# A change to a kernel

A Trainium2 kernel in raw Bass. Each change is traced through the code before it is run; then its result is given, and at the end why.

## The inputs

The reference program's inputs, by name, type and shape:

~~~text
L0_attn_x: float32 [4, 2048, 256]
L0_attn_W_in: float32 [256, 264]
L0_attn_b_in: float32 [264]
L0_attn_W_g: float32 [264, 8]
L0_attn_b_g: float32 [8]
L0_attn_W_out: float32 [264, 256]
L0_attn_b_out: float32 [256]
L0_ffn_wg: float32 [32, 256]
L0_ffn_w1: float32 [32, 256, 256]
L0_ffn_w2: float32 [32, 256, 256]
L0_ffn_w3: float32 [32, 256, 256]
L0_ffn_sw1: float32 [256, 256]
L0_ffn_sw2: float32 [256, 256]
L0_ffn_sw3: float32 [256, 256]
~~~

## The kernel

This version passes the check below. Parts that the changes do not touch are left out, as marked.

~~~python
import concourse.bass as bass
from concourse import mybir
from contextlib import ExitStack
F32 = mybir.dt.float32
F32R = mybir.dt.float32r
BF16 = mybir.dt.bfloat16
I32 = mybir.dt.int32
U32 = mybir.dt.uint32
ALU = mybir.AluOpType
ACT = mybir.ActivationFunctionType
X = mybir.AxisListType.X
P = 128
D = 256
KD = D // P
B, S = 4, 2048
N = B * S
TILES = N // P
GT = 4
GN = GT * P
GROUPS = N // GN
SD = 8
E = 32
EG = 8
KEEP_GROUPS = 4
# ... lines 25 to 31 stand in the diff
WCOL = D + 1
FAR = 65536.0
LSC = D + E
SLOTS = 4
A_PAIRS = N // PAIR
# ... lines 37 to 44 left out
def build(nc, x, w_in, b_in, w_g, b_g, w_out, b_out, wg, w1, w2, w3, sw1, sw2, sw3, out):
    ctx = ExitStack()
    with ctx:
        def sb(name, shape, dt=F32):
            return ctx.enter_context(nc.sbuf_tensor(name, shape, dt))
        def bank(name):
            return ctx.enter_context(nc.psum_tensor(name, [P, 512], F32))
        def sem(name):
            return ctx.enter_context(nc.semaphore(name))
        slot_rows = nc.dram_tensor("slot_rows", (E * STRIDE, ROW), F32).ap()
        y_dram = nc.dram_tensor("y_sum", (N, D), F32).ap()
# ... lines 56 to 59 left out
        w_hl = [sb(f"w_hl{n}", [P, 6, KD, D], F32R) for n in range(2)]
        raw = sb("raw", [P, 3, KD * D])
        rows = [sb(f"rows{n}", [P, GT, ROW]) for n in range(SLOTS)]
        xh = sb("xh", [P, KD, GN], F32R)
        xl = sb("xl", [P, KD, GN], F32R)
        act = sb("act", [P, KD * PAIR])
        acth = sb("acth", [P, KD * PAIR], F32R)
        actl = sb("actl", [P, KD * PAIR], F32R)
        yw = sb("yw", [P, 2, D])
# ... lines 69 to 75 left out
        before = sb("before", [P, P], BF16)
# ... lines 77 to 89 left out
        logits = sb("logits", [P, GT, E])
# ... lines 91 to 100 left out
        meta = sb("meta", [P, 4, 2, 1 + E])
        chosen = sb("chosen", [P, GT, E], BF16)
        sel_sum = sb("sel_sum", [P, GT])
        dest_top = sb("dest_top", [P, GT, 8])
# ... lines 105 to 122 stand in the diff
            at[0] += n
            return scratch[0:parts, at[0] - n:at[0]]
        s_win = carve(P, KD * (D + SD)).rearrange("p (k c) -> p k c", k=KD)
        s_wout = carve(P, KD * D).rearrange("p (k c) -> p k c", k=KD)
# ... lines 127 to 138 left out
        h1, h3, yb, gb = bank("h1"), bank("h3"), bank("yb"), bank("gb")
# ... lines 140 to 158 left out
        xt_ready = sem("xt_ready")
# ... lines 160 to 171 left out
        h3_ready = sem("h3_ready")
# ... lines 173 to 176 left out
        down_ready = sem("down_ready")
# ... lines 178 to 191 left out
        count_step = sem("count_step")
        counts_ready = sem("counts_ready")
        zero_ready = sem("zero_ready")
        raw_loaded = sem("raw_loaded")
# ... lines 196 to 205 stand in the diff
        silu_y = sem("silu_y")
        gated = sem("gated")
        out_ready = sem("out_ready")
        out_stored = [sem(f"out_stored{n}") for n in range(SLOTS)]
# ... lines 210 to 215 left out
        def y_buf(c):
            return rows[c % SLOTS][:, :, :].rearrange("p t c -> p (t c)")[:, 0:GT * D] \
                .rearrange("p (t c) -> p t c", t=GT)
        def is_zero(v):
            return isinstance(v, int) and v <= 0
        def group_loop(eng, body):
            turns = GROUPS // SLOTS - 1
            body(0, 0, 0)
            with eng.Fori(0, turns) as i:
                for n in range(1, SLOTS + 1):
                    body(i * SLOTS + n, i + n // SLOTS, n % SLOTS)
            for n in range(1, SLOTS):
                body(turns * SLOTS + n, turns, n)
# ... lines 229 to 234 left out
        def is_last(g):
            return isinstance(g, int) and g == GROUPS - 1
        def region(i):
            return slice(i * PAIR, i * PAIR + PAIR)
        def expert_loop(eng, section):
            section(0, 0, True)
            with eng.Fori(0, E // 2 - 1) as i:
# ... lines 242 to 253 stand in the diff
                if g >= SLOTS:
                    sp.wait_ge(x_loaded[g % SLOTS], 16 * (g // SLOTS))
                sp.dma_start(x_all[:, GT * g:GT * g + GT, :],
                             x_flat[GN * g:GN * g + GN, :].rearrange("(t p) c -> p t c", p=P)
# ... lines 258 to 262 left out
            sp.dma_start(s_wr, wg).then_inc(setup_loaded, 16)
# ... lines 264 to 269 left out
            with sp.Fori(0, A_PAIRS) as q:
                sp.wait_ge(z_ready, 2 * q + 2)
                sp.dma_start(y_dram[bass.ds(q * PAIR, PAIR), :].rearrange("(t p) c -> p t c", p=P),
                             yw[:, :, :]).then_inc(z_stored, 16)
            def load_raw(e):
                for n, w in enumerate((w1, w3, w2)):
# ... lines 276 to 285 stand in the diff
            load_raw(0)
            sp.wait_ge(counts_ready, 1)
            sp.wait_ge(zero_ready, 1)
# ... lines 289 to 327 stand in the diff
            for c in range(GROUPS):
                if c >= SLOTS:
                    sp.wait_ge(out_stored[c % SLOTS], 16 * (c // SLOTS))
                sp.dma_start(y_buf(c), y_dram[GN * c:GN * c + GN, :].rearrange("(t p) c -> p t c", p=P)
                             ).then_inc(y_loaded[c % SLOTS], 16)
            for n in range(SLOTS):
                sp.wait_ge(out_stored[n], 16 * (GROUPS // SLOTS))
        @block.gpsimd
        def _(pool):
            pool.memset(ident[:, :], 0.0).then_inc(consts_ready, 1)
            pool.memset(before[:, :], 0.0).then_inc(consts_ready, 1)
            pool.memset(ones[:, :], 1.0).then_inc(consts_ready, 1)
            pool.iota(first_row_f[:, :], [[STRIDE, E]], 0, 0, allow_small_or_imprecise_dtypes=True).then_inc(consts_ready, 1)
            pool.iota(row_limit[:, :], [[STRIDE, E]], CAP, 0, allow_small_or_imprecise_dtypes=True).then_inc(consts_ready, 1)
# ... lines 342 to 346 left out
            pool.affine_select(out=before[:, :], in_=before[:, :], compare_op=ALU.is_ge, fill=1.0, base=0,
# ... lines 348 to 355 left out
            slot_bound = pool.to_reg(E * STRIDE - 1)
            token_bound = pool.to_reg(N - 1)
            def hold(sm, value):
                pool.wait_ge(sm, value)
                pool.sem_inc(held, 1)
            for n in range(SLOTS):
                pool.dma_start(primer[0:1, :], wg[n:n + 1, 0:1]).then_inc(scattered[n], 16)
                pool.wait_ge(scattered[n], 16)
            def scatter(g, turn, slot):
                hold(dispatch_ready, g + 1)
                for t in range(GT):
                    for k in range(K):
                        ins = pool.indirect_dma_start(
                            slot_rows, bass.IndirectOffsetOnAxis(dest_idx[slot][:, t, k:k + 1], 0),
                            rows[slot][:, t, :], None, bounds_check=slot_bound, oob_is_err=False)
# ... lines 371 to 400 stand in the diff
                pool.dma_start(out_flat[GN * c:GN * c + GN, :].rearrange("(t p) c -> p t c", p=P), y_buf(c)
                               ).then_inc(out_stored[c % SLOTS], 16)
        @block.tensor
        def _(pe):
# ... lines 405 to 414 left out
            for k in range(KD):
                last = nc.tensor.transpose(h1[:, k * E:k * E + E], s_wr[:, k * P:k * P + P], ident[0:E, 0:E])
            last.then_inc(setup_pe, 1)
# ... lines 418 to 423 left out
            for m in range(KD):
                for j in range(KD):
                    mm(yb[:, m * SD:m * SD + SD], s_wint[:, j, m * P:m * P + P], s_wg[:, j, :], start=(j == 0), stop=False)
                mm(yb[:, m * SD:m * SD + SD], s_wint8[:, m * P:m * P + P], s_wg8, start=False, stop=True)
# ... lines 428 to 436 left out
            pe.wait_ge(wh_ready, 3)
            pe.wait_ge(wl_ready, 3)
            def transposes(rows_t):
                for k in range(KD):
                    for t in range(2):
                        last = nc.tensor.transpose(xt[:, k * PAIR + t * P:k * PAIR + t * P + P],
                                                   rows_t[:, t, k * P:k * P + P], ident[:, :])
                last.then_inc(xt_ready, 1)
            def up(p, wts, cols, between=None):
                pe.wait_ge(xh_ready, p + 1)
                pe.wait_ge(xl_ready, p + 1)
                for n, (dst, taken, made) in enumerate(((h1, silu_ready, h1_ready), (h3, act_ready, h3_ready))):
                    if not is_zero(p):
                        pe.wait_ge(taken, p)
                    for m in range(KD):
                        for k in range(KD):
                            out = dst[:, m * PAIR:m * PAIR + PAIR]
                            high = wts[:, 2 * n, k, m * P:m * P + P]
                            low = wts[:, 2 * n + 1, k, m * P:m * P + P]
                            mm(out, high, xh[:, k, cols], start=(k == 0), stop=False)
                            mm(out, low, xh[:, k, cols], start=False, stop=False)
                            ins = mm(out, high, xl[:, k, cols], start=False, stop=(k == KD - 1))
                    ins.then_inc(made, 1)
                    if n == 0 and between is not None:
                        between()
            def down(p, wts, taken):
                for sm, v in taken:
                    if not is_zero(v):
                        pe.wait_ge(sm, v)
                for t in range(2):
                    pe.wait_ge(acth_ready, 2 * p + t + 1)
                    pe.wait_ge(actl_ready, 2 * p + t + 1)
                    for k in range(KD):
                        c = k * PAIR + t * P
                        dst = yb[:, t * D:t * D + D]
                        mm(dst, acth[:, c:c + P], wts[:, 4, k, :], start=(k == 0), stop=False)
                        mm(dst, acth[:, c:c + P], wts[:, 5, k, :], start=False, stop=False)
                        ins = mm(dst, actl[:, c:c + P], wts[:, 4, k, :], start=False, stop=(k == KD - 1))
                ins.then_inc(down_ready, 1)
            def positions(g):
                pe.wait_ge(chosen_ready, g + 1)
                pe.wait_ge(seen_ready, g + 1)
                if not is_zero(g):
                    pe.wait_ge(pos_taken, g)
                for t in range(GT):
                    mm(pos[:, t, :], before[:, :], chosen[:, t, :], start=True, stop=False)
# ... lines 483 to 487 left out
            def s_and_logits(p, i):
                for t in range(2):
                    dst = ls[t]
                    if not is_zero(p):
                        pe.wait_ge(ls_taken, 2 * p - 1 + t)
                    cols = slice(i * PAIR + t * P, i * PAIR + t * P + P)
# ... lines 494 to 499 left out
                for t in range(2):
                    cols = slice(i * PAIR + t * P, i * PAIR + t * P + P)
                    mm(ls[t][:, 0:D], state_hl[:, cols], wo[:, :], start=False, stop=True).then_inc(ls_ready, 1)
            def transpose_tokens(p, i, slot):
                pe.wait_ge(xn_ready, 2 * p + 2)
                if not is_zero(p):
                    pe.wait_ge(xh_ready, p)
                    pe.wait_ge(xl_ready, p)
                transposes(rows[slot][:, 2 * i:2 * i + 2, :])
            def gate_inputs(p, i):
                pe.wait_ge(xh_ready, p + 1)
                pe.wait_ge(xl_ready, p + 1)
                if not is_zero(p):
# ... lines 513 to 515 left out
                for k in range(KD):
                    mm(gb[0:40, 0:PAIR], wgh[:, k, :], xh[:, k, cols], start=(k == 0), stop=False)
                    mm(gb[0:40, 0:PAIR], wgl[:, k, :], xh[:, k, cols], start=False, stop=False)
                    ins = mm(gb[0:40, 0:PAIR], wgh[:, k, :], xl[:, k, cols], start=False, stop=(k == KD - 1))
# ... lines 520 to 523 left out
            def group(g, turn, slot):
                for i in range(2):
# ... lines 526 to 529 left out
                    if not is_zero(p):
                        down(p - 1, w_hl[1], [(z_ready, 2 * p - 2)])
                    if has_next:
                        gate_inputs(p + 1, 1 - i)
                    if i == 1 and not is_zero(g):
                        positions(g - 1)
                    up(p, w_hl[1], region(i))
                    if has_next:
                        s_and_logits(p + 1, 1 - i)
            group_loop(pe, group)
            down(A_PAIRS - 1, w_hl[1], [(z_ready, 2 * A_PAIRS - 2)])
# ... lines 541 to 570 stand in the diff
            n_setup = [0]
            def done(ins):
                n_setup[0] += 1
                ins.then_inc(setup_act, 1)
            sc.wait_ge(setup_pe, 1)
            done(av(s_wint, xt[:, :].rearrange("p (j c) -> p j c", j=KD), ACT.Copy))
            done(av(wch[:, :, D:LSC], h1[:, 0:KD * E].rearrange("p (k e) -> p k e", k=KD), ACT.Copy))
            sc.wait_ge(dve_consts, DVE_CONSTS)
            done(av(wgh[:, :, 32:40], s_win[:, :, D:D + SD], ACT.Copy))
            done(av(wo[0:SD, :], s_wout8, ACT.Copy))
            done(av(wo[32:32 + SD, :], s_wout8, ACT.Copy))
            sc.wait_ge(setup_pe, 2)
            done(av(wch[:, :, 0:D], h3[:, :].rearrange("p (k c) -> p k c", k=KD), ACT.Copy))
            done(av(wgh[:, :, 0:SD], yb[:, 0:KD * SD].rearrange("p (k c) -> p k c", k=KD), ACT.Copy))
            done(av(wo[96:97, :], ls[0][0:1, 0:D], ACT.Copy))
            def split_high(wts, loads):
                sc.wait_ge(raw_loaded, loads)
                for n in range(3):
                    av(wts[:, 2 * n, :, :], raw_view(n), ACT.Copy).then_inc(wh_ready, 1)
            split_high(w_hl[1], 48)
            assert n_setup[0] == SETUP_ACT
            def norm_sd(chunk, cols=slice(None)):
                sc.wait_ge(var_ready, chunk + 1)
                av(sd[:, cols], sd[:, cols], ACT.Sqrt).then_inc(sd_ready, 1)
            def normalise(g, turn, slot, tiles):
                sc.wait_ge(norm_ready, norm_chunk(turn, slot))
                if not is_zero(turn):
                    sc.wait_ge(scattered[slot], turn * SCATTERS + 16)
                for t in tiles:
                    c = norm_column(slot) + t
                    av(rows[slot][:, t, 0:D], x_all[:, bass.ds(g * GT + t, 1), :].rearrange("p a c -> p (a c)"),
                       ACT.Identity, bias=shift[:, c:c + 1], scale=rstd[:, c:c + 1]).then_inc(xn_ready, 1)
            def exps(g):
                sc.wait_ge(centred, g + 1)
                av(ex[:, :, :], ex[:, :, :], ACT.Exp).then_inc(exp_ready, 1)
            def take_ls(p, i, g):
                for t in range(2):
                    n = 2 * p + t
                    sc.wait_ge(ls_ready, n + 1)
                    if i == 0 and t == 0 and not is_zero(g):
                        sc.wait_ge(centred, g)
                    av(s_all[:, bass.ds(n, 1), :].rearrange("p a c -> p (a c)"), ls[t][:, 0:D], ACT.Copy)
                    av(logits[:, 2 * i + t, :], ls[t][:, D:LSC], ACT.Copy).then_inc(ls_taken, 1)
            def xhigh(p, cols, wait=None):
                sc.wait_ge(xt_ready, p + 1)
                if wait is not None:
                    sc.wait_ge(*wait)
                av(xh[:, :, cols], xt[:, :].rearrange("p (k t) -> p k t", k=KD), ACT.Copy).then_inc(xh_ready, 1)
            def silu(p):
                sc.wait_ge(h1_ready, p + 1)
                if not is_zero(p):
                    sc.wait_ge(actl_ready, 2 * p)
                av(act[:, :], h1[:, :], ACT.Silu).then_inc(silu_ready, 1)
            def act_high(p):
                sc.wait_ge(act_ready, p + 1)
                if not is_zero(p):
                    sc.wait_ge(down_ready, p)
                for t in range(2):
                    av(tile_cols(acth, t), tile_cols(act, t), ACT.Copy).then_inc(acth_ready, 1)
            def take_z(p):
                sc.wait_ge(down_ready, p + 1)
                if not is_zero(p):
                    sc.wait_ge(z_stored, 16 * p)
                for t in range(2):
                    av(yw[:, t, :], yb[:, t * D:t * D + D], ACT.Copy).then_inc(z_ready, 1)
            def gates(p):
                sc.wait_ge(gb_ready, p + 1)
                if is_zero(p):
                    sc.wait_ge(wl_ready, 3)
                else:
                    sc.wait_ge(states_ready, p)
                av(gate, gb[0:SD, 0:PAIR], ACT.Tanh, bias=gate_bias[:, :], scale=0.5).then_inc(tanh_ready, 1)
                sc.wait_ge(tanh_ready, p + 1)
                av(omg, gate, ACT.Copy, bias=0.5, scale=-0.5).then_inc(omg_ready, 1)
                sc.wait_ge(omg_ready, p + 1)
                av(gate, gate, ACT.Copy, bias=0.5, scale=0.5).then_inc(gate_ready, 1)
            def states_high(p, i):
                sc.wait_ge(states_ready, p + 1)
                if not is_zero(p - 1):
                    sc.wait_ge(ls_ready, 2 * p - 2)
# ... lines 651 to 654 left out
            xhigh(0, region(0))
# ... lines 656 to 659 left out
            def group(g, turn, slot):
                for i in range(2):
                    p = g * 2 + i
                    has_next = i == 0 or not is_last(g)
                    if has_next:
                        xhigh(p + 1, region(1 - i), None if is_zero(p) else (h3_ready, p))
                    if i == 0 and not is_zero(g):
# ... lines 667 to 669 left out
                    if not is_zero(p):
                        take_z(p - 1)
                    silu(p)
# ... lines 673 to 676 left out
                    act_high(p)
                    if has_next:
                        take_ls(p + 1, 1 - i, g + i)
                    if i == 1 and slot == 0 and not is_zero(g):
                        norm_sd(turn + 1)
            group_loop(sc, group)
# ... lines 683 to 707 stand in the diff
                av(y_buf(c), y_buf(c), ACT.Silu).then_inc(silu_y, 1)
        @block.vector
        def _(ve):
            v = nc.vector
# ... lines 712 to 739 left out
            done(v.tensor_scalar(gate_bias[:, :], gb[0:SD, 0:1], s_bg, 0.5, ALU.add, ALU.mult))
            ve.wait_ge(setup_act, 8)
            done(v.tensor_tensor(wcl[:, :, 0:D], h3[:, :].rearrange("p (k c) -> p k c", k=KD),
                                 wch[:, :, 0:D].bitcast(F32), ALU.subtract))
            done(v.tensor_tensor(wgl[:, :, 0:SD], yb[:, 0:KD * SD].rearrange("p (k c) -> p k c", k=KD),
                                 wgh[:, :, 0:SD].bitcast(F32), ALU.subtract))
            done(v.tensor_tensor(bias_low.bitcast(F32R), ls[0][0:1, 0:D], wo[96:97, :].bitcast(F32), ALU.subtract))
            assert n_setup[0] == SETUP_DVE
            def split_low(wts, splits):
                ve.wait_ge(wh_ready, splits)
                for n in range(3):
                    v.tensor_tensor(wts[:, 2 * n + 1, :, :], raw_view(n), wts[:, 2 * n, :, :].bitcast(F32),
                                    ALU.subtract).then_inc(wl_ready, 1)
            split_low(w_hl[1], 3)
            def settled(sm, value):
                ve.wait_ge(sm, value)
                v.memset(pad[:, :], 0.0)
            def statistics(g, turn, slot):
                ve.wait_ge(x_loaded[slot], turn * 16 + 16)
                if not is_zero(g):
                    ve.wait_ge(mean_ready, g * GT)
                for t in range(GT):
                    tile = g * GT + t
                    if not isinstance(g, int):
                        tile = nc.s_assert_within(tile, 0, TILES - 1, skip_runtime_bounds_check_because=
                                                  "the last turn skips the groups behind the last one")
                    v.bn_stats(stats[:, t, :], x_all[:, bass.ds(tile, 1), :].rearrange("p a c -> p (a c)")
# ... lines 767 to 770 left out
            def variances(groups, cols=slice(None)):
                ve.wait_ge(mean_ready, groups * GT)
                v.tensor_scalar(sd[:, cols], mean_var[:, cols, 1], EPS_LN, None, ALU.add).then_inc(var_ready, 1)
            def scale_and_shift(chunk, groups, cols=slice(None)):
# ... lines 775 to 780 left out
                v.tensor_scalar(half_var[:, cols], mean_var[:, cols, 1], -0.5, -0.5 * EPS_LN, ALU.mult, ALU.add)
                link(v.reciprocal(rstd0[:, cols], sd[:, cols]))
                link(v.tensor_tensor(newton[:, cols], rstd0[:, cols], rstd0[:, cols], ALU.mult))
                link(v.tensor_tensor(newton[:, cols], newton[:, cols], half_var[:, cols], ALU.mult))
                if not is_zero(groups):
                    ve.wait_ge(xn_ready, groups * GT)
                link(v.scalar_tensor_tensor(rstd[:, cols], newton[:, cols], 1.5, rstd0[:, cols], ALU.add, ALU.mult))
                v.scalar_tensor_tensor(shift[:, cols], mean_var[:, cols, 0], -1.0, rstd[:, cols], ALU.mult, ALU.mult
                                       ).then_inc(norm_ready, 1)
            def statistics_ahead(g, turn, slot):
                ahead = (g + LEAD, turn + (slot + LEAD) // SLOTS, (slot + LEAD) % SLOTS)
                if isinstance(g, int):
                    return
                if slot in (3, 0):
                    with ve.If(turn < GROUPS // SLOTS - (2 if slot else 1)):
# ... lines 796 to 801 left out
            def xlow(p, cols, wait=None):
                ve.wait_ge(xh_ready, p + 1)
                if wait is not None:
                    ve.wait_ge(*wait)
                v.tensor_tensor(xl[:, :, cols], xt[:, :].rearrange("p (k t) -> p k t", k=KD),
                                xh[:, :, cols].bitcast(F32), ALU.subtract).then_inc(xl_ready, 1)
            def gate_act(p):
                ve.wait_ge(h3_ready, p + 1)
                ve.wait_ge(silu_ready, p + 1)
                v.tensor_tensor(act[:, :], act[:, :], h3[:, :], ALU.mult).then_inc(act_ready, 1)
            def act_low(p):
                if not is_zero(p):
                    ve.wait_ge(down_ready, p)
                for t in range(2):
                    ve.wait_ge(acth_ready, 2 * p + t + 1)
                    v.tensor_tensor(tile_cols(actl, t), tile_cols(act, t), tile_cols(acth, t).bitcast(F32),
                                    ALU.subtract).then_inc(actl_ready, 1)
            def recurrence(p, i, starts):
                ve.wait_ge(gate_ready, p + 1)
                v.scalar_tensor_tensor(omg, gb[32:32 + SD, 0:PAIR], b_in_state[:, :], omg, ALU.add, ALU.mult
                                       ).then_inc(gated_in, 1)
                if not is_zero(p):
                    ve.wait_ge(states_ready, p)
                    if not is_zero(p - 1):
# ... lines 826 to 828 left out
                before = GN - 1 if i == 0 else PAIR - 1
                v.tensor_tensor_scan(states[:, region(i)], gate, omg, 0.0 if starts else states[:, before:before + 1],
                                     ALU.mult, ALU.add).then_inc(states_ready, 1)
# ... lines 832 to 845 left out
            def route_centre(g):
# ... lines 847 to 849 left out
                route_link(g, v.reduce_max(top[:, :], logits[:, :, :], X))
                v.tensor_tensor(ex[:, :, :], logits[:, :, :], over(top[:, :].unsqueeze(2), [P, GT, E]), ALU.subtract
                                ).then_inc(centred, 1)
            def route_groups(g, slot):
# ... lines 854 to 862 left out
                v.tensor_copy(rows[slot][:, :, TOK], token[:, bass.ds(g * GT, GT)])
# ... lines 864 to 870 left out
            def route_experts(g):
                mark_best(g, g_marked, g_max, g_top)
                route_link(g, v.tensor_scalar(g_keep[:, :, :], g_marked[:, :, 0:EG], MARK, -4.0, ALU.is_lt, ALU.mult))
                route_unlinked(g, v.tensor_tensor(masked[:, :, 0:E].rearrange("p t (g e) -> p t g e", g=EG),
                                                  ex[:, :, :].rearrange("p t (g e) -> p t g e", g=EG),
                                                  over(g_keep[:, :, :].unsqueeze(3), [P, GT, EG, E // EG]), ALU.add))
# ... lines 877 to 883 left out
            def route_weights(g, slot):
                ve.wait_ge(chosen_ready, g + 1)
                route_link(g, v.tensor_tensor(sel[:, :, :], ex[:, :, :], chosen[:, :, :], ALU.mult))
                route_link(g, v.reduce_sum(sel_sum[:, :], sel[:, :, :], X))
                route_link(g, v.scalar_tensor_tensor(sel_sum[:, :], total[:, :], EPS_W, sel_sum[:, :], ALU.mult, ALU.add))
                route_link(g, v.reciprocal(sel_sum[:, :], sel_sum[:, :]))
                v.tensor_tensor(rows[slot][:, :, WCOL:ROW], sel[:, :, :],
                                over(sel_sum[:, :].unsqueeze(2), [P, GT, E]), ALU.mult).then_inc(route_step, 1)
                step[0] += 1
            def route_place(g):
# ... lines 894 to 896 left out
                v.scalar_tensor_tensor(dest[:, :, :], dest[:, :, :], FAR, pos, ALU.mult, ALU.add).then_inc(pos_taken, 1)
# ... lines 898 to 900 left out
                route_unlinked(g, v.scalar_tensor_tensor(dest[:, :, :], dest[:, :, :], 1.0, chosen[:, :, :],
                                                         ALU.add, ALU.mult))
            def route_send(g, slot):
# ... lines 904 to 908 left out
                v.tensor_scalar(dest_idx[slot][:, :, :], dest_top[:, :, 0:K], -1.0, None, ALU.add
                                ).then_inc(dispatch_ready, 1)
                v.tensor_tensor(seen[:, :], seen[:, :], seen_new[:, :], ALU.add).then_inc(seen_ready, 1)
# ... lines 912 to 920 left out
            xlow(0, region(0))
            recurrence(0, 0, True)
            states_low(0, 0)
            def group(g, turn, slot):
                before_slot = (slot - 1) % SLOTS
                for i in range(2):
                    p = g * 2 + i
                    has_next = i == 0 or not is_last(g)
                    if has_next:
                        xlow(p + 1, region(1 - i), None if is_zero(p) else (h3_ready, p))
                    if i == 0:
                        if slot == 1:
                            scale_and_shift(turn + 1, g + 1)
                        if not is_zero(g):
                            route_groups(g - 1, before_slot)
                    elif not is_zero(g):
                        statistics_ahead(g, turn, slot)
                        route_weights(g - 1, before_slot)
                    if has_next:
                        recurrence(p + 1, 1 - i, i == 1 and slot == SLOTS - 1)
                    if not is_zero(g):
# ... lines 942 to 947 left out
                    gate_act(p)
                    if i == 1:
                        if not is_zero(g):
                            route_send(g - 1, before_slot)
                        route_centre(g)
                    act_low(p)
                    if i == 0 and not is_zero(g):
# ... lines 955 to 964 left out
            v.memset(rows[1][:, 0:2, 0:TOK], 0.0)
            v.memset(rows[1][:, 0:2, WCOL:ROW], 0.0)
            v.memset(rows[1][:, 0:2, TOK:TOK + 1], FAR).then_inc(zero_ready, 1)
            ve.wait_ge(cnt_ready, 1)
            steps = [0]
            def count_link(ins):
                steps[0] += 1
# ... lines 972 to 1024 stand in the diff
                ve.wait_ge(gated, c + 1)
                v.tensor_tensor(y_buf(c), y_buf(c), x_all[:, GT * c:GT * c + GT, :], ALU.add).then_inc(out_ready, 1)
SETUP_ACT = 8
# ... lines 1028 to 1045 left out
~~~

## The check

Each version is built for the chip and then run in the instruction-level simulator with its race detector on. The run must end, and the outputs must be finite and agree with the reference within bounds. A version can fail by a data race, a semaphore race, a deadlock, NaN or inf, wrong values, a read of memory that it has not written, or a refusal by the build. The simulator fills memory that was never written with NaN and refuses most reads of bytes that still belong to an earlier tile.

## Change 1, to the kernel above

~~~diff
--- before.py
+++ after.py
@@ -25,7 +25,7 @@
 K = 4
 CAP = int(1.25 * N * K / E)
 PAIR = 2 * P
-PAIRS_MAX = CAP // PAIR
+PAIRS = CAP // PAIR - 1
 STRIDE = CAP + PAIR
 ROW = D + 1 + E
 TOK = D
@@ -105,18 +105,21 @@
         dest_idx = [sb(f"dest_idx{n}", [P, GT, K], U32) for n in range(SLOTS)]
         seen_new = sb("seen_new", [P, E])
         seen = sb("seen", [P, E], BF16)
-        n_pairs = sb("n_pairs", [1, E], I32)
+        has_fifth = sb("has_fifth", [1, E], I32)
+        n_zeros = sb("n_zeros", [1, E], I32)
         n_rows = sb("n_rows", [1, E], I32)
-        y_idx = sb("y_idx", [P, 2], U32)
+        y_idx = sb("y_idx", [P, 3, 2], U32)
         pad = sb("pad", [P, 1])
         primer = sb("primer", [2, 1])
         gate, omg, states = raw[0:SD, 0, 0:PAIR], raw[0:SD, 1, 0:PAIR], raw[0:SD, 2, :]
         half_var, rstd0, newton = (raw[:, 0, PAIR + n * SLOTS * GT:PAIR + (n + 1) * SLOTS * GT] for n in range(3))
         sel = raw[:, 0, 2 * PAIR - GT * E:].rearrange("p (t e) -> p t e", t=GT)
         dest = raw[:, 1, PAIR:PAIR + GT * E].rearrange("p (t e) -> p t e", t=GT)
-        counts, n_pairs_f, n_tmp = (logits[:, n, :] for n in range(3))
+        counts, n_zeros_f, n_tmp = (logits[:, n, :] for n in range(3))
         zero_rows = rows[1][:, 0:2, :]
-        row_in = rows[0]
+        row_in = [rows[0][:, 0:2, :], rows[0][:, 2:4, :], rows[2][:, 0:2, :]]
+        y_out = [yw[:, :, :]] + [rows[3][:, :, :].rearrange("p t c -> p (t c)")[:, n * 2 * D:(n + 1) * 2 * D]
+                                 .rearrange("p (t c) -> p t c", t=2) for n in range(2)]
         scratch = s_all[:, :, :].rearrange("p t c -> p (t c)")
         at = [0]
         def carve(parts, n):
@@ -196,10 +199,10 @@
         wh_ready = sem("wh_ready")
         wl_ready = sem("wl_ready")
         zeros_stored = sem("zeros_stored")
-        row_loaded = sem("row_loaded")
+        row_loaded = [sem(f"row_loaded{n}") for n in range(3)]
         meta_taken = sem("meta_taken")
         y_ready = sem("y_ready")
-        added = [sem(f"added{n}") for n in range(2)]
+        added = [sem(f"added{n}") for n in range(3)]
         held = sem("held")
         sums_done = sem("sums_done")
         y_loaded = [sem(f"y_loaded{n}") for n in range(SLOTS)]
@@ -242,12 +245,34 @@
                 section(i * 2 + 1, 1, False)
                 section(i * 2 + 2, 0, False)
             section(E - 1, 1, False)
-        def pair_loop(eng, e, first, inner):
-            n = eng.value_load(n_pairs[0:1, bass.ds(e, 1)], min_val=1, max_val=PAIRS_MAX)
-            first()
-            with eng.If(n > 1):
-                with eng.Fori(1, n) as _:
-                    inner()
+        def row_buffer(slot):
+            return 2 if slot == PAIRS else slot % 2
+        def row_fills(e, slot):
+            return 2 * e + slot // 2 + 1 + slot % 2
+        def y_buffer(slot):
+            return 2 if slot == PAIRS else (slot + 1) % 2
+        def y_uses(e, slot):
+            return 2 * e + slot // 2 - (slot + 1) % 2
+        class PairCounter:
+            def __init__(self, eng, name):
+                self.eng, self.pairs, self.fifths = eng, eng.alloc_register(name + "_pair"), \
+                    eng.alloc_register(name + "_fifth")
+                eng.reg_mov(self.pairs, 0)
+                eng.reg_mov(self.fifths, 0)
+            def now(self):
+                return self.eng.snap(self.pairs)
+            def fifths_now(self):
+                return self.eng.snap(self.fifths)
+            def next(self, slot):
+                self.eng.reg_add(self.pairs, self.pairs, 1)
+                if slot == PAIRS:
+                    self.eng.reg_add(self.fifths, self.fifths, 1)
+        def slots(eng, e, body):
+            fifth = eng.value_load(has_fifth[0:1, bass.ds(e, 1)], min_val=0, max_val=1)
+            for slot in range(PAIRS):
+                body(slot)
+            with eng.If(fifth > 0):
+                body(PAIRS)
         @block.sync
         def _(sp):
             def load_x(g):
@@ -276,10 +301,18 @@
                     sp.dma_start(raw_view(n),
                                  w[bass.ds(e, 1), :, :].rearrange("a (k p) n -> p (a k) n", p=P)
                                  ).then_inc(raw_loaded, 16)
+            zeros = sp.alloc_register("sp_zeros")
+            sp.reg_mov(zeros, 0)
             def store_zeros(e):
                 n = sp.value_load(n_rows[0:1, bass.ds(e, 1)], min_val=0, max_val=CAP)
-                sp.dma_start(slot_rows[bass.ds(e * STRIDE + n, PAIR), :].rearrange("(t p) c -> p t c", p=P),
-                             zero_rows).then_inc(zeros_stored, 16)
+                stores = sp.value_load(n_zeros[0:1, bass.ds(e, 1)], min_val=1, max_val=PAIRS)
+                with sp.Fori(0, stores) as j:
+                    row = nc.s_assert_within(e * STRIDE + n + j * PAIR, 0, E * STRIDE - PAIR,
+                                             skip_runtime_bounds_check_because="the last store starts before the "
+                                             "fifth pair, or there is one store, behind at most CAP rows")
+                    sp.dma_start(slot_rows[bass.ds(row, PAIR), :].rearrange("(t p) c -> p t c", p=P),
+                                 zero_rows).then_inc(zeros_stored, 16)
+                    sp.reg_add(zeros, zeros, 16)
             sp.wait_ge(state_low, A_PAIRS)
             sp.wait_ge(state_high2, A_PAIRS)
             sp.wait_ge(dispatch_ready, GROUPS)
@@ -289,39 +322,43 @@
             store_zeros(0)
             for n in range(SLOTS):
                 sp.wait_ge(scattered[n], 16 + SCATTERS * (GROUPS // SLOTS))
-            sp.wait_ge(zeros_stored, 16)
-            pair = sp.alloc_register("sp_pair")
-            sp.reg_mov(pair, 1)
-            def copy_rows(e, j):
-                sp.dma_start(row_in[:, 0:2, :],
-                             slot_rows[bass.ds(e * STRIDE + j * PAIR, PAIR), :].rearrange("(t p) c -> p t c", p=P)
-                             ).then_inc(row_loaded, 16)
-            def load_rows(e, j):
-                q = sp.snap(pair)
-                sp.wait_ge(xt_ready, q + A_PAIRS)
-                sp.wait_ge(meta_taken, q)
-                copy_rows(e, j)
-                sp.reg_add(pair, pair, 1)
-            def section(e, following):
-                n = sp.value_load(n_pairs[0:1, bass.ds(e, 1)], min_val=1, max_val=PAIRS_MAX)
-                if following:
+            count = PairCounter(sp, "sp")
+            def load_rows(e, j, buf, started=2):
+                if started >= 2:
+                    q = count.now()
+                    sp.wait_ge(xt_ready, q + A_PAIRS - 1)
+                    sp.wait_ge(meta_taken, q - 1)
+                sp.dma_start(row_in[buf], slot_rows[bass.ds(e * STRIDE + j * PAIR, PAIR), :]
+                             .rearrange("(t p) c -> p t c", p=P)).then_inc(row_loaded[buf], 16)
+                count.next(0)
+            def section(e, first, last):
+                fifth = sp.value_load(has_fifth[0:1, bass.ds(e, 1)], min_val=0, max_val=1)
+                load_rows(e, 1, row_buffer(0), 1 if first else 2)
+                if not last:
                     sp.wait_ge(wh_ready, e * 3 + 6)
                     sp.wait_ge(wl_ready, e * 3 + 6)
                     load_raw(e + 1)
                     store_zeros(e + 1)
-                with sp.If(n > 1):
-                    with sp.Fori(1, n) as j:
-                        load_rows(e, j)
-                if following:
-                    sp.wait_ge(zeros_stored, e * 16 + 32)
-                    load_rows(e + 1, 0)
-                else:
-                    load_rows(0, 0)
-            copy_rows(0, 0)
-            with sp.Fori(0, E - 1) as e:
-                section(e, True)
-            section(E - 1, False)
-            q = sp.snap(pair)
+                load_rows(e, 2, row_buffer(1))
+                load_rows(e, 3, row_buffer(2))
+                def next_first(slot):
+                    if last:
+                        load_rows(0, 0, row_buffer(slot))
+                    else:
+                        sp.wait_ge(zeros_stored, sp.snap(zeros))
+                        load_rows(e + 1, 0, row_buffer(slot))
+                with sp.If(fifth > 0):
+                    load_rows(e, 4, row_buffer(3))
+                    next_first(4)
+                with sp.If(fifth < 1):
+                    next_first(3)
+            sp.wait_ge(zeros_stored, sp.snap(zeros))
+            load_rows(0, 0, 1, 0)
+            section(0, True, False)
+            with sp.Fori(1, E - 1) as e:
+                section(e, False, False)
+            section(E - 1, False, True)
+            q = count.now()
             sp.wait_ge(xt_ready, q + A_PAIRS)
             sp.wait_ge(meta_taken, q)
             sp.wait_ge(sums_done, 1)
@@ -371,30 +408,32 @@
                         ins.then_inc(scattered[slot], 16)
             group_loop(pool, scatter)
             pool.wait_ge(z_stored, 16 * A_PAIRS)
-            for t in range(2):
-                pool.dma_start(primer[t:t + 1, :], wg[t:t + 1, 0:1]).then_inc(added[t], 16)
-            pair = pool.alloc_register("pool_pair")
-            pool.reg_mov(pair, 0)
-            def add_pair(p):
+            pool.dma_start(primer[0:1, :], wg[0:1, 0:1]).then_inc(added[2], 16)
+            count = PairCounter(pool, "pool")
+            def add_pair(slot):
+                p = count.now()
+                buf = y_buffer(slot)
                 for t in range(2):
-                    hold(y_ready, 2 * p + t + 3)
+                    hold(y_ready, 2 * p + t + 1)
                     pool.indirect_dma_start(
-                        y_dram, bass.IndirectOffsetOnAxis(y_idx[:, t:t + 1], 0), yw[:, t, :], None,
-                        bounds_check=token_bound, oob_is_err=False, compute_op=ALU.add).then_inc(added[t], 16)
-                pool.reg_add(pair, pair, 1)
-            def section(e, slot, is_first):
-                def first():
-                    p = pool.snap(pair)
-                    if not is_first:
-                        for t in range(2):
-                            pool.wait_ge(added[t], p * 16 + 16)
-                    add_pair(p)
-                pair_loop(pool, e, first, lambda: add_pair(pool.snap(pair)))
+                        y_dram, bass.IndirectOffsetOnAxis(y_idx[:, buf, t:t + 1], 0), y_out[buf][:, t, :], None,
+                        bounds_check=token_bound, oob_is_err=False, compute_op=ALU.add).then_inc(added[buf], 16)
+                count.next(slot)
+            def all_added(e):
+                for slot in (0, 1):
+                    pool.wait_ge(added[y_buffer(slot)], 32 * (y_uses(e, slot) + (slot == 0)))
+                pool.wait_ge(added[2], 32 * count.fifths_now() + 16)
+            def section(e, w_slot, is_first):
+                def body(slot):
+                    if not (is_first and slot == 0):
+                        add_pair(slot)
+                    if slot == 0 and not is_first:
+                        all_added(e)
+                slots(pool, e, body)
             pool.wait_ge(counts_ready, 1)
             expert_loop(pool, section)
-            p = pool.snap(pair)
-            for t in range(2):
-                pool.wait_ge(added[t], p * 16 + 16)
+            add_pair(0)
+            all_added(E)
             pool.sem_inc(sums_done, 1)
             for c in range(GROUPS):
                 pool.wait_ge(out_ready, c + 1)
@@ -541,30 +580,33 @@
             positions(GROUPS - 1)
             pe.wait_ge(seen_ready, GROUPS + 1)
             mm(cnt, ones[:, :], seen[:, :], start=True, stop=True).then_inc(cnt_ready, 1)
-            pair = pe.alloc_register("pe_pair")
-            pe.reg_mov(pair, 0)
-            def look_ahead(q):
-                pe.wait_ge(row_loaded, q * 16 + 16)
+            count = PairCounter(pe, "pe")
+            def look_ahead(q, buf, fills):
+                pe.wait_ge(row_loaded[buf], fills * 16)
                 pe.wait_ge(xh_ready, q + A_PAIRS)
                 pe.wait_ge(xl_ready, q + A_PAIRS)
-                transposes(row_in)
+                transposes(row_in[buf])
             def down_before(q, wts):
                 down(q + (A_PAIRS - 1), wts, [(y_ready, q * 2)])
-            look_ahead(0)
+            look_ahead(0, 1, 1)
             pe.wait_ge(z_ready, 2 * A_PAIRS)
             pe.wait_ge(counts_ready, 1)
-            def section(e, slot, is_first):
-                def one_pair(before_slot):
-                    q = pe.snap(pair)
-                    up(q + A_PAIRS, w_hl[slot], bass.ds((q % 2) * PAIR, PAIR), lambda: look_ahead(q + 1))
-                    if before_slot is not None:
-                        down_before(q, w_hl[before_slot])
-                    pe.reg_add(pair, pair, 1)
+            def section(e, w_slot, is_first):
+                def body(slot):
+                    q = count.now()
+                    fills = count.fifths_now() + 1 if slot == PAIRS else row_fills(e, slot)
+                    up(q + A_PAIRS, w_hl[w_slot], bass.ds((q % 2) * PAIR, PAIR),
+                       lambda: look_ahead(q + 1, row_buffer(slot), fills))
+                    if slot > 0:
+                        down_before(q, w_hl[w_slot])
+                    elif not is_first:
+                        down_before(q, w_hl[1 - w_slot])
+                    count.next(slot)
                 pe.wait_ge(wh_ready, e * 3 + 6)
                 pe.wait_ge(wl_ready, e * 3 + 6)
-                pair_loop(pe, e, lambda: one_pair(None if is_first else 1 - slot), lambda: one_pair(slot))
+                slots(pe, e, body)
             expert_loop(pe, section)
-            down_before(pe.snap(pair), w_hl[1])
+            down_before(count.now(), w_hl[1])
         @block.scalar
         def _(sc):
             av = nc.scalar.activation
@@ -683,25 +725,21 @@
             exps(GROUPS - 1)
             take_z(A_PAIRS - 1)
             split_high(w_hl[0], 96)
-            pair = sc.alloc_register("act_pair")
-            sc.reg_mov(pair, 0)
+            count = PairCounter(sc, "act")
             xhigh(A_PAIRS, region(0), (h3_ready, A_PAIRS - 1))
             sc.wait_ge(counts_ready, 1)
-            def one_pair():
-                q = sc.snap(pair)
-                p = q + A_PAIRS
-                silu(p)
-                xhigh(p + 1, bass.ds(((q + 1) % 2) * PAIR, PAIR), (h3_ready, p))
-                act_high(p)
-                sc.reg_add(pair, pair, 1)
-            def section(e, slot, is_first):
-                def first():
-                    p = sc.snap(pair) + A_PAIRS
-                    one_pair()
-                    if not (isinstance(e, int) and e == E - 1):
+            def section(e, w_slot, is_first):
+                def body(slot):
+                    q = count.now()
+                    p = q + A_PAIRS
+                    silu(p)
+                    xhigh(p + 1, bass.ds(((q + 1) % 2) * PAIR, PAIR), (h3_ready, p))
+                    act_high(p)
+                    if slot == 0 and not (isinstance(e, int) and e == E - 1):
                         sc.wait_ge(down_ready, p)
-                        split_high(w_hl[1 - slot], e * 48 + 144)
-                pair_loop(sc, e, first, one_pair)
+                        split_high(w_hl[1 - w_slot], e * 48 + 144)
+                    count.next(slot)
+                slots(sc, e, body)
             expert_loop(sc, section)
             for c in range(GROUPS):
                 sc.wait_ge(y_loaded[c % SLOTS], 16 * (c // SLOTS) + 16)
@@ -972,53 +1010,53 @@
                 ins.then_inc(count_step, 1)
                 ve.wait_ge(count_step, steps[0])
             count_link(v.tensor_scalar(counts, cnt, float(CAP), None, ALU.min))
-            count_link(v.tensor_scalar(n_pairs_f, counts, float(PAIR), 1.0, ALU.is_gt, ALU.add))
-            for m in range(2, PAIRS_MAX):
-                count_link(v.tensor_scalar(n_tmp, counts, float(PAIR * m), None, ALU.is_gt))
-                count_link(v.tensor_tensor(n_pairs_f, n_pairs_f, n_tmp, ALU.add))
+            count_link(v.tensor_scalar(n_zeros_f, counts, float(PAIR), 1.0, ALU.is_lt, ALU.add))
+            for m in range(2, PAIRS):
+                count_link(v.tensor_scalar(n_tmp, counts, float(PAIR * m), None, ALU.is_lt))
+                count_link(v.tensor_tensor(n_zeros_f, n_zeros_f, n_tmp, ALU.add))
             count_link(v.tensor_copy(n_rows[:, :], counts[0:1, :]))
-            v.tensor_copy(n_pairs[:, :], n_pairs_f[0:1, :]).then_inc(counts_ready, 1)
+            count_link(v.tensor_copy(n_zeros[:, :], n_zeros_f[0:1, :]))
+            v.tensor_scalar(has_fifth[:, :], counts[0:1, :], float(PAIR * PAIRS), None, ALU.is_gt
+                            ).then_inc(counts_ready, 1)
             split_low(w_hl[0], 6)
-            pair = ve.alloc_register("dve_pair")
-            ve.reg_mov(pair, 0)
-            def take_meta(q):
-                ve.wait_ge(row_loaded, q * 16 + 16)
+            count = PairCounter(ve, "dve")
+            def take_meta(q, buf, fills):
+                ve.wait_ge(row_loaded[buf], fills * 16)
                 v.tensor_copy(meta[:, bass.ds(q % 4, 1), :, :].rearrange("p a t c -> p (a t) c"),
-                              row_in[:, 0:2, TOK:ROW]).then_inc(meta_taken, 1)
-            def take_y_before(q, e):
+                              row_in[buf][:, :, TOK:ROW]).then_inc(meta_taken, 1)
+            def take_y_before(q, e, buf, uses):
                 ve.wait_ge(meta_taken, q)
                 ve.wait_ge(down_ready, q + A_PAIRS)
+                if not is_zero(uses):
+                    ve.wait_ge(added[buf], uses)
                 for t in range(2):
-                    ve.wait_ge(added[t], q * 16)
                     m = meta[:, bass.ds((q + 3) % 4, 1), t, :].rearrange("p a c -> p (a c)")
-                    v.tensor_copy(y_idx[:, t:t + 1], m[:, 0:1])
-                    v.tensor_scalar(yw[:, t, :], yb[:, t * D:t * D + D], m[:, bass.ds(e + 1, 1)], None, ALU.mult
-                                    ).then_inc(y_ready, 1)
+                    v.tensor_copy(y_idx[:, buf, t:t + 1], m[:, 0:1])
+                    v.tensor_scalar(y_out[buf][:, t, :], yb[:, t * D:t * D + D], m[:, bass.ds(e + 1, 1)], None,
+                                    ALU.mult).then_inc(y_ready, 1)
             ve.wait_ge(z_stored, 16 * A_PAIRS)
-            v.memset(pad[:, :], 0.0).then_inc(y_ready, 2)
-            take_meta(0)
+            take_meta(0, 1, 1)
             xlow(A_PAIRS, region(0), (h3_ready, A_PAIRS - 1))
             ve.wait_ge(counts_ready, 1)
-            def one_pair(e_before):
-                q = ve.snap(pair)
-                p = q + A_PAIRS
-                take_meta(q + 1)
-                xlow(p + 1, bass.ds(((q + 1) % 2) * PAIR, PAIR), (h3_ready, p))
-                gate_act(p)
-                if e_before is not None:
-                    take_y_before(q, e_before)
-                act_low(p)
-                ve.reg_add(pair, pair, 1)
-            def section(e, slot, is_first):
-                def first():
-                    p = ve.snap(pair) + A_PAIRS
-                    one_pair(None if is_first else e - 1)
-                    if not (isinstance(e, int) and e == E - 1):
+            def section(e, w_slot, is_first):
+                def body(slot):
+                    q = count.now()
+                    p = q + A_PAIRS
+                    fifths = count.fifths_now()
+                    take_meta(q + 1, row_buffer(slot), fifths + 1 if slot == PAIRS else row_fills(e, slot))
+                    xlow(p + 1, bass.ds(((q + 1) % 2) * PAIR, PAIR), (h3_ready, p))
+                    gate_act(p)
+                    if not (is_first and slot == 0):
+                        take_y_before(q, e - 1 if slot == 0 else e, y_buffer(slot),
+                                      fifths * 32 + 16 if slot == PAIRS else y_uses(e, slot) * 32)
+                    act_low(p)
+                    if slot == 0 and not (isinstance(e, int) and e == E - 1):
                         ve.wait_ge(down_ready, p)
-                        split_low(w_hl[1 - slot], e * 3 + 9)
-                pair_loop(ve, e, first, lambda: one_pair(e))
+                        split_low(w_hl[1 - w_slot], e * 3 + 9)
+                    count.next(slot)
+                slots(ve, e, body)
             expert_loop(ve, section)
-            take_y_before(ve.snap(pair), E - 1)
+            take_y_before(count.now(), E - 1, y_buffer(0), y_uses(E, 0) * 32)
             for c in range(GROUPS):
                 ve.wait_ge(silu_y, c + 1)
                 v.tensor_tensor(y_buf(c), y_buf(c), s_all[:, GT * c:GT * c + GT, :], ALU.mult).then_inc(gated, 1)
~~~

### Trace

1. The diff in order.
   - Constants: `PAIRS = CAP // PAIR - 1` replaces `PAIRS_MAX`. CAP = 1280 and PAIR = 256, so PAIRS = 4. STRIDE = 1536 and A_PAIRS = 32.
   - Buffers: `has_fifth`, `n_zeros`, `y_idx` [P,3,2]; three `row_in` views in rows[0] and rows[2]; three `y_out` views, being yw and two in rows[3].
   - Semaphores: `row_loaded` becomes three, `added` becomes three.
   - Helpers: `row_buffer`, `row_fills`, `y_buffer`, `y_uses`, `PairCounter`, `slots`.
   - sync: `store_zeros` loops and counts in a register; row loads run two ahead.
   - gpsimd: one primer on `added[2]`; `hold` values go from `2*p+t+3` to `2*p+t+1`; `all_added`.
   - tensor: `look_ahead` takes a buffer and fill count; `down_before` is unaltered.
   - scalar: same steps inside `slots`.
   - vector: new counts; `take_meta` and `take_y_before` per buffer; the memset that raised `y_ready` by 2 is removed.

2. Do the zero rows reach the end of the pairs that are now always read? `n_zeros` = 1 + (c<256) + (c<512) + (c<768).
   - c = 100 gives 4 stores, rows 100 to 1123, past 1024.
   - c = 256 gives 3 stores, up to 1024 exactly.
   - c = 1000 gives 1 store, up to 1256.
   - c = 1100 sets `has_fifth` (above 1024), and one store reaches 1356, past 1280.
   - c = 1280 gives rows 1280 to 1535, inside the stride.

   Coverage holds.

3. Does `zeros_stored` cover every store? `sp.reg_add(zeros, zeros, 16)` follows each `then_inc(zeros_stored, 16)`, and the wait takes `sp.snap(zeros)`, the full total. No partial sum of several DMAs can pass, so this closes.

4. Row buffers. The first load is `load_rows(0, 0, 1, 0)`, buffer 1, count 0 to 1. Then pair 1 goes to buffer 0 with no wait, count 2. Pair 2 goes to buffer 1 with q = 2: `xt_ready` >= 33 and `meta_taken` >= 1, which is pair 0 transposed and its meta copied. Pair 3 goes to buffer 0 with q = 3: `xt_ready` >= 34, pair 1. Without a fifth pair the next first row pair takes buffer 1; with one, pair 4 takes buffer 1 and the next first takes buffer 2. No reuse comes closer than two pairs, so the waits cover it.

5. Fill counts. `row_fills(0, slot)` for slots 0 to 3 is 1, 2, 2, 3 in buffers 0, 1, 0, 1. Buffer 1 has one earlier fill from the initial load, so 2 and 3 are right. e = 1, slot 0 gives 3 in buffer 0, after two fills in section 0. e = 31, slot 3 gives 62 + 1 + 1 + 1 = 65, in line with 1 + 2*32. Buffer 2 uses `fifths_now() + 1`, with the register raised only after the body. These counts agree.

6. Are rows[0] and rows[3] free? sync waits for all `scattered` totals before the first row load. The first DVE write into rows[3] would follow `take_meta`, which waits on a row load issued after those waits. The views end at column 1024 of 4 * 289 = 1156. The scatter reads are ordered first.

7. Output buffers. `y_uses(0, 2)` = 0 for buffer 1, `y_uses(1, 0)` = 1, `y_uses(1, 2)` = 2. For buffer 0, slots 1 and 3 give 0 and 1, then 2 at e = 1. Each use has two DMAs of 16, and the waits ask for multiples of 32, all earlier uses in full. Buffer 2 asks `fifths * 32 + 16`, with 16 from the primer. The Trainium skill's page "DMA: Bandwidth & Descriptors" warns that a shared semaphore may be filled by a later DMA; here no later use is issued before the full total is seen, so it does not bite.

8. `y_ready` from zero. The old base came from `v.memset(pad[:, :], 0.0).then_inc(y_ready, 2)`, now removed. The printed increments left are the two in `take_y_before`, one per t. The old gpsimd wait of 3 for its first tile matched 2 + 1, so no left-out line adds to it. The new wait `hold(y_ready, 2 * p + t + 1)` asks 1 and 2 for p = 0, matching the new base. Does the tensor queue's wait also match?

9. That wait is `down(q + (A_PAIRS - 1), wts, [(y_ready, q * 2)])`. By hand:
   - Section 0, slot 0: q = 0, `up(32)`, look-ahead, no down because `is_first`; `count.next` makes the count 1.
   - Section 0, slot 1: q = 1, `up(33)`, then `down_before(1, w_hl[0])`. `is_zero(v)` is false for a register value, so the queue executes `pe.wait_ge(y_ready, 2)`.

   Before the change the memset had supplied that 2. Now two tiles must already have been scaled by the DVE.

10. Can the DVE deliver them? Its first `take_y_before` runs at section 0, slot 1 with q = 1, and begins with `ve.wait_ge(meta_taken, 1)` and `ve.wait_ge(down_ready, 33)`. `down_ready` rises once per `down`: 32 times for pairs 0 to 31 of the first phase, the last being `down(A_PAIRS - 1, ...)`. The 33rd increment is at the end of the very `down` that stands behind `pe.wait_ge(y_ready, 2)`. Nobody else raises either semaphore in the printed code.

11. Could another route supply it? ACT in slot 0 waits `down_ready` >= p = 32, which is met. In slot 1 it runs silu(33), then `act_high(33)`, which needs `down_ready` >= 33 and stalls as well. gpsimd holds at `y_ready` >= 1. sync soon stalls on `xt_ready`. The cycle is tensor on `y_ready` 2, vector on `down_ready` 33.

12. Does it depend on data or schedule? Slots 0 to 3 run for every expert without a branch, so slot 1 of expert 0 is always entered. At general q the wait 2q asks for pair q-1's result, while only 2(q-1) increments can exist before that pair's down.

13. Remaining places, briefly. `all_added(1)` asks buffer 1 for 32 * (1 + 1) = 64: slot 2 of section 0 and the add just issued, correct. `meta` holds four pairs, and reading slot (q+3)%4 while writing (q+1)%4 is disjoint. Operands are legal: the DVE reads the yb bank and writes SBUF, and gpsimd touches no PSUM.

14. Weighing: the row, zero and addition counters close. The tensor queue's threshold kept a base of 2 that the vector queue no longer gives. This stops every schedule at the first down of the expert phase, before any race over the new output buffers could arise. A stop with all queues waiting is the forecast.

Verdict before the run: it deadlocks (chance of passing: 3 in 100).

### Result

The version deadlocked.

~~~text
DeadlockException: Deadlock detected!
simulate(): machine quiescent with 7 timeline(s) still parked — deadlock:
  Core 0: DVE waits for PE, PE waits for DVE.
  The program has branches, so an instruction said to be still to come may never run.
  Core 0: DVE is stuck at I-10364 (FusedRegOps, just before kernel.py:1034): down_ready (Sem137) is 32 and must be >= 33. PE I-3056 (Matmult, kernel.py:513) would add 1, but comes 15 instructions after I-10092, where PE is stuck; 19 more instructions would add to it.
  Core 0: PE is stuck at I-10092 (FusedRegOps, just before kernel.py:511): y_ready (Sem166) is 0 and must be >= 2. DVE I-8140 (TensorScalarPtr, kernel.py:1035) would add 1, but comes 3 instructions after I-10364, where DVE is stuck; 39 more instructions would add to it.
  Core 0: SP is stuck at I-304 (RegisterAlu, just before kernel.py:331): xt_ready (Sem119) is 35 and must be >= 36. PE I-3103 (Matmult, kernel.py:481) would add 1, but comes 39 instructions after I-10092, where PE is stuck; 17 more instructions would add to it.
  Core 0: PL is stuck at I-804 (EventSemaphore, just before kernel.py:418): y_ready (Sem166) is 0 and must be >= 1. DVE I-8140 (TensorScalarPtr, kernel.py:1035) would add 1, but comes 3 instructions after I-10364, where DVE is stuck; 39 more instructions would add to it.
  Core 0: ACT is stuck at I-5849 (Activation, kernel.py:671): down_ready (Sem137) is 32 and must be >= 33. PE I-3056 (Matmult, kernel.py:513) would add 1, but comes 15 instructions after I-10092, where PE is stuck; 19 more instructions would add to it.
~~~

## Trying a fix

Steps 9 to 11 found it: PE holds at `y_ready` 0 of 2, DVE at `down_ready` 32 of 33. The `down` at count q reuses `yb` after pair q-2, so it may ask only 2q - 2. `hold` already starts from zero.

~~~diff
--- before.py
+++ after.py
@@ -588,5 +588,5 @@
                 transposes(row_in[buf])
             def down_before(q, wts):
-                down(q + (A_PAIRS - 1), wts, [(y_ready, q * 2)])
+                down(q + (A_PAIRS - 1), wts, [(y_ready, q * 2 - 2)])
             look_ahead(0, 1, 1)
             pe.wait_ge(z_ready, 2 * A_PAIRS)
~~~

At q = 1 the wait asks 0, and the earlier wait on `z_ready` guards `yb`. At later q it asks exactly the two increments of each pair up to q-2, so the bank has been read and the cycle is gone. The final `down_before` follows the same count. The risk is a fault in the row, zero or addition buffers that the stop hid; their counts close in the trace. Chance of passing: 85 in 100.

The patched version ran through, but was refused by a rule of the check.

~~~text
negative_wait: it waits on a semaphore against a negative constant, or a register that may be negative, for which a chip waits for ever: leave such a wait out: ['PE_tmp_3032', 'PE_tmp_3121', 'PE_tmp_3210', 'PE_tmp_3307', 'PE_tmp_3433', 'PE_tmp_3526', 'PE_tmp_3615', 'PE_tmp_3708', 'PE_tmp_3805', 'PE_tmp_3924', 'PE_tmp_4017', 'PE_tmp_4106', 'PE_tmp_4199', 'PE_
loaded_wait: it waits on a semaphore against a value that is loaded from memory and that nothing bounds; a chip waits for ever on a negative one: load it with value_load(min_val=, max_val=), which asserts them, or wait against max(value, 0): ['PE_tmp_3032', 'PE_tmp_3121', 'PE_tmp_3210', 'PE_tmp_3307', 'PE_tmp_3433', 'PE_tmp_3526', 'PE_tmp_3615', 'PE_tmp_3708', 'PE_tmp_3805', 'PE_tmp_3924', 'PE_tmp_4017', 'PE_tmp_4106', 'PE_tmp_4199', 'PE_
~~~

### A second try, on top of the first

The first try's cause held: the run now ends, so the cycle is gone. Its patch fell short: the form of the new wait is refused. The printed part of the message, cut within its lists, names only `PE_tmp` registers. `q * 2 - 2` is 0 or more when it runs, since the first `down_before` has q = 1, but `reg_mov(self.pairs, 0)` lets the register be 0, and then the value would be -2; a chip would wait for ever on it. The repair must give the same threshold without a subtraction: a register that counts the downs done, raised after each, holds q - 1. The change's `sp.wait_ge(meta_taken, q - 1)` has the same shape and likely stands in the cut part; a register started one load late replaces it.

~~~diff
--- before.py
+++ after.py
@@ -324,12 +324,16 @@
                 sp.wait_ge(scattered[n], 16 + SCATTERS * (GROUPS // SLOTS))
             count = PairCounter(sp, "sp")
+            behind = sp.alloc_register("sp_behind")
+            sp.reg_mov(behind, 0)
             def load_rows(e, j, buf, started=2):
                 if started >= 2:
-                    q = count.now()
-                    sp.wait_ge(xt_ready, q + A_PAIRS - 1)
-                    sp.wait_ge(meta_taken, q - 1)
+                    q = sp.snap(behind)
+                    sp.wait_ge(xt_ready, q + A_PAIRS)
+                    sp.wait_ge(meta_taken, q)
                 sp.dma_start(row_in[buf], slot_rows[bass.ds(e * STRIDE + j * PAIR, PAIR), :]
                              .rearrange("(t p) c -> p t c", p=P)).then_inc(row_loaded[buf], 16)
                 count.next(0)
+                if started >= 1:
+                    sp.reg_add(behind, behind, 1)
             def section(e, first, last):
                 fifth = sp.value_load(has_fifth[0:1, bass.ds(e, 1)], min_val=0, max_val=1)
@@ -587,6 +591,9 @@
                 pe.wait_ge(xl_ready, q + A_PAIRS)
                 transposes(row_in[buf])
+            downs = pe.alloc_register("pe_downs")
+            pe.reg_mov(downs, 0)
             def down_before(q, wts):
-                down(q + (A_PAIRS - 1), wts, [(y_ready, q * 2 - 2)])
+                down(q + (A_PAIRS - 1), wts, [(y_ready, pe.snap(downs) * 2)])
+                pe.reg_add(downs, downs, 1)
             look_ahead(0, 1, 1)
             pe.wait_ge(z_ready, 2 * A_PAIRS)
~~~

`downs` is 0 at the first down and q - 1 at each later one, so every threshold of the version that ran is kept. `behind` is 1 when the third load waits and stays one less than the load count. Both start at 0 and only rise. The new risk is one more register on each of two queues, and a refused wait elsewhere that the cut list hides, such as one built from `y_uses`. Chance of passing: 82 in 100.

The patched version passed the check.

The code keeps `downs` and `behind` in step with the counts, and the run shows that no wait is refused; the patched version was not run on a chip. The threshold of the first try cures the deadlock: PE still waits until pair q - 2 has left `yb`. The second try keeps every threshold, so the program waits as it did after the first; by itself it only gives the waits a form that the check accepts. The message also offers a wait against `max(value, 0)`, so a threshold without a subtraction is one repair and not the only one. The sync hunk was not tested alone, so whether its old wait would have been refused is not proven.

## Why change 1 failed

A wait may ask only for increments that can come without the work behind it. The code decides this; before the change the memset's 2 covered the gap. A chip would hang too: the Trainium skill's page on debugging hangs names unsatisfiable semaphore waits as a cause. The check adds that a register waited on must be provably not negative, even where its run-time value is never negative.

The trace in hindsight. The forecast was right. Steps 8 to 11 decided it, and they hold. Step 8 inferred that no left-out line adds to `y_ready`; the message's 0 settles that for this point. The closures in steps 2 to 7 and 13 mostly concern work beyond the stop, so the first run tested little of them. The patched version leaves those counts and thresholds as they were, and passed with the data of the check.

To carry over. When a change removes an increment that gives a semaphore its starting base, recompute every wait on that semaphore on every queue, and run the first trip by hand to see whether each producer stands behind its own consumer's wait. Build the new threshold so that it can be shown never to be negative, for example from a count that starts at zero and only rises, or with `max(value, 0)` around a subtraction that no bound shows to be safe.
